# A change to a kernel

A Trainium2 kernel in raw Bass. Each change is traced through the code before it is run; then its result is given, and at the end why.

## The inputs

From the reference program:

~~~python
kernel_name = 'mk_decoder_postln_d4_seqx_r8_a9c818'
~~~

The reference program's inputs, by name, type and shape:

~~~text
x: float32 [16, 64, 128]
ctx_1024: float32 [16, 64, 128]
mask_BxSx1_ff1: float32 [16, 64, 1]
mask_BxS2_bk0: bool [16, 64]
mask_SxS2_bk1: bool [64, 64]
mask_Bx1xSxS2_ik1: int32 [16, 1, 64, 64]
L0_attn_Wq_w: float32 [128, 128]
L0_attn_Wq_b: float32 [128]
L0_attn_Wk_w: float32 [128, 128]
L0_attn_Wk_b: float32 [128]
L0_attn_Wv_w: float32 [128, 128]
L0_attn_Wv_b: float32 [128]
L0_attn_Wo_w: float32 [128, 128]
L0_attn_Wo_b: float32 [128]
L0_attn_Ww_w: float32 [16, 128]
L0_attn_Ww_b: float32 [16]
L0_attn_Wr_w: float32 [16, 128]
L0_attn_Wr_b: float32 [16]
L0_xattn_WQ: float32 [128, 128]
L0_xattn_bQ: float32 [128]
L0_xattn_WK: float32 [128, 128]
L0_xattn_bK: float32 [128]
L0_xattn_WV: float32 [128, 128]
L0_xattn_bV: float32 [128]
L0_xattn_WO: float32 [128, 128]
L0_xattn_bO: float32 [128]
L0_ffn_wqkv: float32 [2, 128, 1536]
L0_ffn_q_scale: float32 [2, 64]
L0_ffn_k_scale: float32 [2, 64]
L0_ffn_wo: float32 [2, 512, 128]
L0_ffn_ln_g: float32 [2, 128]
L0_ffn_ln_b: float32 [2, 128]
L0_ffn_w1: float32 [2, 128, 682]
L0_ffn_b1: float32 [2, 682]
L0_ffn_w2: float32 [2, 341, 128]
L0_ffn_b2: float32 [2, 128]
L1_attn_W_qkv: float32 [384, 128]
L1_xattn_Wq: float32 [128, 128]
L1_xattn_bq: float32 [128]
L1_xattn_Wk: float32 [128, 128]
L1_xattn_bk: float32 [128]
L1_xattn_Wv: float32 [128, 128]
L1_xattn_bv: float32 [128]
L1_xattn_Wo: float32 [128, 128]
L1_xattn_bo: float32 [128]
L1_ffn_scores: float32 [512, 8]
L1_ffn_expert_weights: float32 [512, 2]
L1_ffn_top_experts: int32 [512, 2]
L1_ffn_w1: float32 [128, 1024]
L1_ffn_w2: float32 [1024, 128]
L2_attn_W_in: float32 [128, 128]
L2_attn_b_in: float32 [128]
L2_attn_W_out: float32 [128, 128]
L2_attn_b_out: float32 [128]
L2_attn_decay: float32 []
L2_attn_mix: float32 []
L2_xattn_Wqkv: float32 [128, 384]
L2_xattn_bqkv: float32 [384]
L2_xattn_Wo: float32 [128, 128]
L2_xattn_bo: float32 [128]
L2_ffn_w_router: float32 [16, 128]
L2_ffn_gate_up_proj: float32 [16, 128, 512]
L2_ffn_down_proj: float32 [16, 256, 128]
L2_ffn_w_gate: float32 [256, 128]
L2_ffn_w_up: float32 [256, 128]
L2_ffn_w_down: float32 [128, 256]
L3_attn_W_q: float32 [128, 128]
L3_attn_W_k: float32 [128, 128]
L3_attn_W_v: float32 [128, 128]
L3_attn_W_o: float32 [128, 128]
L3_attn_b_o: float32 [128]
L3_attn_rel_emb: float32 [511, 8]
L3_xattn_Wq: float32 [128, 128]
L3_xattn_Wk: float32 [128, 128]
L3_xattn_Wv: float32 [128, 128]
L3_xattn_Wo: float32 [128, 128]
L3_ffn_Wg: float32 [8, 128]
L3_ffn_W1: float32 [8, 128, 512]
L3_ffn_b1: float32 [8, 512]
L3_ffn_W2: float32 [8, 512, 128]
L3_ffn_b2: float32 [8, 128]
~~~

## The kernel

This version passes the check below. Parts that the changes do not touch are left out, as marked.

~~~python
from contextlib import ExitStack
import numpy as np
import concourse.bass as bass
from concourse import mybir
ALU = mybir.AluOpType
ACT = mybir.ActivationFunctionType
F32 = mybir.dt.float32
I32 = mybir.dt.int32
U8 = mybir.dt.uint8
BF16 = mybir.dt.bfloat16
AX = mybir.AxisListType
P = 128
B, S = 16, 64
TOK = B * S
HALF = TOK // 2
NB = HALF // S
NT = HALF // P
MT = 2 * NT
MB = 2 * NB
# ... lines 20 to 24 left out
NE3, NF3 = 8, 512
ATT = ["x0", "a1", "x1", "x2", "a3", "x3"]
FIRST = [("Aw", 416), ("Ab", 416), ("ident", 128), ("blocks", 128), ("seq_of", 8), ("neghalf", 1)]
REST = [("Ao", 128), ("Abo", 128), ("par16", 2), ("par32", 2), ("pair16", 8), ("pair32", 16),
        ("causal", 64), ("down16", 16), ("down8", 8), ("cosq", 64), ("sinq", 64),
# ... lines 30 to 33 left out
for _l in range(2):
    REST += [(f"f{_l}.b1a", 3), (f"f{_l}.b1g", 3), (f"f{_l}.b2", 1), (f"f{_l}.g", 1), (f"f{_l}.b", 1),
# ... lines 36 to 42 stand in the diff
    EARLY += [(f"f{_l}.wqkv", 1536), (f"f{_l}.wo", 512), (f"f{_l}.w1", 2 * HID), (f"f{_l}.w2", 384)]
EARLY += [("g.w1", 1024), ("g.w2", 1024)]
# ... lines 45 to 60 left out
        for lag, step in enumerate(steps):
# ... lines 62 to 64 left out
LOCAL_BANK = {"q": (6,), "k": (1,), "tq": (5,), "tk": (4,), "sc": (3,), "v": (3,), "tp": (7,), "va": (0, 2), "out":
# ... lines 66 to 108 left out
def local_plan():
    rows, queue = {}, {}
# ... lines 111 to 120 left out
    for _ in rows:
        found = {}
        for step, ns in queue.items():
# ... lines 124 to 140 left out
        rank, start, n, step = min(picks, key=lambda p: p[1])
        engine, name = step.split(".")
        us, _, freed = rows[n, step]
# ... lines 144 to 147 left out
            for b in LOCAL_BANK[name]:
                held[b] = freed
# ... lines 150 to 156 stand in the diff
CHAIN_BANK = {"k": 4, "v": 7, "q": 4, "tu0": 3, "tu1": 3, "va0": 6, "va1": 7, "fo": 5, "y": 2, "x": 5, "in": 7, "up0":
              5, "up1": 2, "dn": 4, "lg": 0, "rk": 6}
CHAIN_RANK = {"pe.sc": 2.5, "pe.v": 9.5, "pe.tu": -5.0, "pe.rel": -11.0, "dve.mix": 6.0, "act.ex": 11.5, "pe.va": 3.0,
              "pe.y": -2.5, "pe.x": -0.5, "dve.re": 5.5, "pool.xb": 19.5, "dve.on": 0.5, "act.k": -9.0, "act.o": -8.0,
              "dve.v": -10.5, "pe.up": -13.0, "pool.ce": -1.0, "act.pt": -4.0, "pe.fo": -3.5, "act.up": 4.5,
              "act.rel": -2.0, "pe.in": -12.0, "act.in": 9.5, "pool.kv": -1.0, "act.q": -8.0, "act.x": -2.0,
              "act.out": -7.5, "pe.dn": -3.0, "dve.scan": -6.5, "pe.q": -1.5, "pe.k": -2.0, "dve.fi": -9.5, "pool.rs":
              2.0, "dve.sc": -6.5, "pe.lg": -2.5, "dve.e1": 1.5, "pe.rk": 5.0, "dve.e2": 14.0, "dve.sl": 10.5,
# ... lines 165 to 183 left out
def chain_rows(name, t, s_):
    rows = []
    if name in ATT:
        src = [] if name[0] == "x" else ["x"]
        if name == "x3":
            rows += [("pool.kv", 0, []), ("pe.q", 0, ["x"]), ("act.q", 0, ["pe.q"])]
        else:
            rows += [("pe.k", 0, src), ("act.k", 0, ["pe.k"]), ("pool.kv", 0, ["act.k"])]
# ... lines 192 to 198 stand in the diff
            if name not in ("a1", "x1"):
                rows.append(("pool.ce", h, ["dve.sc"]))
            rows += [("act.ex", h, ["dve.sc" if name in ("a1", "x1") else "pool.ce"]), ("pe.tu", h, ["act.ex"]),
                     ("act.pt", h, ["pe.tu"])]
        rows += [("pe.va", 0, ["act.pt", "dve.v"]), ("dve.on", 0, ["pe.va"])]
        if name == "x2" and s_ == 0:
            return rows
        rows += [("pe.fo", 0, ["dve.on"]), ("act.o", 0, ["pe.fo"]), ("pe.y", 0, ["act.o"])]
    elif name == "ema":
        rows += [("dve.mix", 0, ["x"]), ("pe.in", 0, ["dve.mix"]), ("act.in", 0, ["pe.in"]), ("dve.scan", 0, ["act.in"]),
                 ("pe.y", 0, ["dve.scan"])]
    elif name != "gelu" or t < NT:
        rows.append(("pe.y", 0, ["g"] if name == "gelu" else []))
    if name in BIASED:
        rows.append(("pool.xb", 0, ["normed"]))
    return rows + [("dve.re", 0, ["pe.y"] * (name != "gelu" or t < NT) + ["pool.xb"] * (name in BIASED) + ["x"] * (name == "gelu")),
                   ("pool.rs", 0, ["dve.re"]), ("dve.fi", 0, ["pool.rs"]), ("pe.x", 0, ["dve.fi"]), ("act.x", 0, ["pe.x"])]
# ... lines 216 to 222 stand in the diff
def tile_order(stages):
    own = [(k, name, t) for k, name in enumerate(stages) if name != "g" for t in range(MT)]
# ... lines 225 to 292 left out
    for _ in jobs:
# ... lines 294 to 341 left out
WIDE3 = 2 * NF3 + 4
# ... lines 343 to 347 left out
def decoder(nc, small, early, xperm, xtok, ctxT, mrow, mcol, mtok, pad_rows, att_rows, ik_rows, exw,
# ... lines 349 to 351 left out
    n_first = sum(n for _, n in FIRST)
    RAWS, VS_WIDE, VS_NARROW = 3, 6, 4
    slots_x = nc.dram_tensor("slots_x", (BLOCKS * P, P + 1), F32, kind="Internal").ap()
    back_y = nc.dram_tensor("back_y", (TOK + BLOCKS * P, P), F32, kind="Internal").ap()
# ... lines 356 to 362 stand in the diff
        def sem(name):
            return ctx.enter_context(nc.semaphore(name))
        loaded = width - len(ATT) * P
        W = sb("W", [P, loaded])
        big = sb("big", [P, 12288])
# ... lines 368 to 373 left out
        HT = sb("HT", [P, MB, S])
        CT = sb("CT", [P, TOK])
        Q = sb("Q", [P, VS_WIDE, 2, P])
        VX = sb("VX", [P, VS_WIDE, 16, 9])
        VX32 = sb("VX32", [P, VS_NARROW, 32, 5])
# ... lines 379 to 384 left out
        OB = sb("OB", [P, 4, P])
        WO = sb("WO", [P, len(ATT), P])
        oT = sb("oT", [P, 2, P])
# ... lines 388 to 393 stand in the diff
        mixed = sb("mixed", [P, 3, P])
        x2b = sb("x2b", [P, 2])
# ... lines 396 to 400 left out
        BV = sb("BV", [P, 3, P])
# ... lines 402 to 417 left out
        zero = sb("zero", [P, P])
# ... lines 419 to 438 left out
        def w(name, a=0, b=None):
            o, n = at[name]
            return W[:, o + a:o + (n if b is None else b)]
# ... lines 442 to 457 left out
        before = PM[:, :, :, :].rearrange("p a b q -> p (a b q)")[:, 0:(BLOCKS + 1) * NE2].rearrange("p (j e) -> p j e", e=NE2)
# ... lines 459 to 470 left out
        def room(a, n, pattern, **k):
            return big[:, a:a + n].rearrange(pattern, **k)
# ... lines 473 to 479 left out
        SS = room(2112, 64, "p (j n) -> p j n", j=2)
        SG = room(2176, 64, "p (j n) -> p j n", j=2)
        QK = room(2304, 512, "p (j n) -> p j n", j=2)
        VW = room(2816, 256, "p (j n) -> p j n", j=2)
        VJ = room(3072, 1024, "p (j s n) -> p j s n", j=2, s=4)
        AM = room(5120, 1024, "p (j s n) -> p j s n", j=2, s=8)
        QTp = room(7168, 256, "p (j n) -> p j n", j=2)
        first_w = [cap[:, i].rearrange("p b k -> p (b k)")[:, 0:WIDE2] for i in range(2)] + [
# ... lines 488 to 493 stand in the diff
                    Q[:, :, :, :].rearrange("p a c q -> p (a c q)")[:, 0:2 * NF3]]
        XK = [VX32[:, :, :, :].rearrange("p a h d -> p (a h d)")[:, 0:EARLY3 * (P + 1)].rearrange("p (t n) -> p t n", t=EARLY3),
              HT[:, :, :].rearrange("p b k -> p (b k)")[:, 0:EARLY3 * (P + 1)].rearrange("p (t n) -> p t n", t=EARLY3)]
# ... lines 497 to 506 left out
        first_in, rest_in, masks_in, f0_in, f1_in, g_in, e2_in, e3_in, wo_in = (sem(n) for n in (
# ... lines 508 to 511 left out
        dve_link, act_link, pool_link = sem("dve_link"), sem("act_link"), sem("pool_link")
        pool_init, init_dve, mixed_ready, mixed_full, quad_ready, masked = (sem(n) for n in (
# ... lines 514 to 517 left out
        z_ready, ss0_ready, vw_ready, am_ready, vj_ready = (sem(n) for n in (
            "z_ready", "ss0_ready", "vw_ready", "am_ready", "vj_ready"))
        q_full, v_full, k_full, scored, turned, valued, folded, y_full, x_turned, inner_full, rel_full = (sem(n) for n in (
            "q_full", "v_full", "k_full", "scored", "turned", "valued", "folded", "y_full", "x_turned", "inner_full", "rel_full"))
        q_split, k_copied, k_split, exped, pt_ready, o_ready, xt_ready, ht_ready, inner_ready, rel_ready = (sem(n) for n in (
# ... lines 523 to 552 left out
        xg_in = [sem(f"xg_in{i}") for i in range(2)]
        xg3_in = [(xg_in[0], 16), (xg_in[1], 16 * (len(BATCHES) - 1)), (f0_in, 16), (f1_in, 16), (g_in, 16), (token_in, 16)]
# ... lines 555 to 560 stand in the diff
            "x1": dict(i=2, heads=16, scale=8 ** -0.5, mask=None, ctx=True),
            "x2": dict(i=3, heads=32, scale=4 ** -0.5, mask=1, ctx=True),
            "a3": dict(i=4, heads=16, scale=8 ** -0.5, mask="rel", ctx=False),
# ... lines 564 to 570 left out
        def tile(ap, t):
            return ap[:, t * P:(t + 1) * P]
# ... lines 573 to 588 left out
        def q_slot(name, t):
            return heads_at[name, t] % VS_WIDE
        def values_of(name, t):
            if name == "x2":
                return VX32[:, t % VS_NARROW], 5
            if name == "x3":
                return (values3[:, t] if t < MT - 1 else vx7[:, :, :]), 9
            return VX[:, wide_at[name, t] % VS_WIDE], 9
        def bc(ap, shape, dim):
            return ap.unsqueeze(dim).to_broadcast(shape)
        def numbers(row, n, top, engine):
            return list(nc.values_load_multi_w_load_instructions(row[0:1, 0:n], engines=[engine], min_val=0, max_val=top,
# ... lines 601 to 606 stand in the diff
        def whole(work):
            for _ in work:
                pass
        def woven(engine, chain, first_ffn):
            layers, after = first_ffn(), chain(1)
            for step, name, t, h in chain(0):
                if name == "x0":
                    for _ in range(LOCAL_HEAD[engine].get((step, t), 0)):
# ... lines 615 to 622 left out
        def _(sp):
            sp.dma_start(W[:, 0:n_first], small[:, 0:n_first]).then_inc(first_in, 16)
            sp.dma_start(XP, xperm).then_inc(first_in, 16)
            sp.dma_start(W[:, n_first:], small[:, n_first:loaded]).then_inc(rest_in, 16)
            for b in range(2):
                r = slice(b * S, (b + 1) * S)
                for dst, rows_ in ((cap[:, 0, 0:MT], mrow), (m_pad, pad_rows), (m_ik, ik_rows)):
                    sp.dma_start(dst[r], rows_.rearrange("p (t b) k -> p t b k", b=2)[r, :, b, :]).then_inc(masks_in, 16)
# ... lines 631 to 645 left out
            a1, a2 = eat["f1.wqkv"][0], eat["g.w1"][0]
            sp.wait_ge(ot_stored, 8)
# ... lines 648 to 656 stand in the diff
                         allow_slow_non_contiguous=True).then_inc(e3_in, 16)
            sp.dma_start(slots_x[:, P:P + 1].rearrange("(i p) n -> p i n", p=P), token_of[:, :].unsqueeze(2),
                         allow_slow_non_contiguous=True).then_inc(e2_in, 16)
# ... lines 660 to 664 left out
            def slots_in(slots, blocks):
                for i, (a, b) in enumerate(BATCHES):
                    rows = pr[:, :, :, :, :].rearrange("p z i b k -> p (z i) (b k)")
                    home = rows[:, a:b, :] if b <= 16 else sm[:, 0:2, :].rearrange("p z (i n) -> p (z i) n", n=P)[:, a - 16:b - 16, :]
                    sp.dma_start(home, slots[a * P:b * P, 0:P].rearrange("(i p) n -> p i n", p=P)).then_inc(xg_in[min(i, 1)], 16)
                sp.dma_start(token_of[:, 0:blocks].unsqueeze(2), slots[:, P:P + 1].rearrange("(i p) n -> p i n", p=P),
                             allow_slow_non_contiguous=True).then_inc(token_in, 16)
            sp.wait_ge(scattered, 16 * MT)
            slots_in(slots_x, BLOCKS)
            sp.wait_ge(y_stored, 16 * BLOCKS)
# ... lines 675 to 692 stand in the diff
                sp.dma_start(e3_w[:, e:e + 4, 0:NF3], e3w1[e:e + 4].rearrange("e p n -> p e n")).then_inc(e3_in, 16)
                for c in range(4):
# ... lines 695 to 723 left out
        def _(pe):
            due = Tally()
            hold = {}
            def fill(b, used_by):
                if b in hold:
                    pe.wait_ge(*hold[b])
                hold[b] = (used_by, due(used_by))
                return bank[b]
# ... lines 732 to 734 left out
            for step, g in lagged(MIX0, 8):
# ... lines 736 to 739 left out
                if step == "state":
                    pe.wait_ge(vw_ready, due(vw_ready))
                    pe.transpose(fill(2, qT_ready)[:, 0:P], QK[:, j, 0:P], ident).then_inc(qT_full, 1)
                    pe.wait_ge(vj_ready, due(vj_ready))
# ... lines 744 to 751 left out
                if step == "mix":
# ... lines 753 to 760 left out
                    if g == 1:
                        pe.wait_ge(mixed_ready, 1)
# ... lines 763 to 790 left out
            def chain(part):
                at_ = {}
# ... lines 793 to 796 left out
                for step, name, u, t, s_, h in planned[part]["pe"]:
# ... lines 798 to 801 left out
                    if a:
# ... lines 803 to 805 left out
                        own_q = Q[:, q_slot(name, t), :, :]
# ... lines 807 to 810 left out
                    if step == "in":
                        pe.wait_ge(inp_ready, due(inp_ready))
                        mm(fill(BK["in"], inner_ready)[:, 0:P], w("ema.in"), tile(YF, t), start=True, stop=True).then_inc(inner_full, 1)
                    if step == "y" and not a:
# ... lines 815 to 829 left out
                        elif name == "ema":
                            pe.wait_ge(ema_ready, due(ema_ready))
                            mm(ps[:, 0:P], tile(G[:, 1, :], t % 4), w("ema.out"), start=True, stop=True).then_inc(y_full, 1)
                        else:
                            pe.transpose(ps[:, 0:P], tile(YF, t), ident).then_inc(y_full, 1)
                    if step in ("k", "v"):
                        if a["ctx"]:
                            pe.wait_ge(masks_in, MASKS_IN)
                        else:
                            pe.wait_ge(xt_ready, at_["x", t])
                    if step == "k":
                        mm(fill(BK["k"], k_copied)[:, 0:P], w(f"{name}.k") if wide else mixed[:, 2, :], tile(src, t), start=True,
                           stop=True).then_inc(k_full, 1)
                        at_["k", u] = due(k_split)
                    if step == "v":
                        values(fill(BK["v"], v_split), tile(src, t), w(f"{name}.v"), wide).then_inc(v_full, 1)
                        at_["v", t] = due.now(v_split)
                    if step == "q":
                        pe.wait_ge(xt_ready, at_["x", t])
                        mm(fill(BK["q"], q_split)[:, 0:P], w(f"{name}.q") if wide else mixed[:, 1, :], tile(XT, t), start=True,
# ... lines 850 to 859 stand in the diff
                        freed = {None: centered, "rel": rel_added}.get(a["mask"], capped)
                        ps = [fill(r, freed) for r in range(2)]
                        for c in range(2):
                            for b in range(2):
                                for r in range(2):
                                    rows, m = slice(r * S, (r + 1) * S), slice(b * S, (b + 1) * S)
# ... lines 866 to 877 left out
                    if step == "va":
                        pe.wait_ge(pt_ready, at_["p", u])
                        pe.wait_ge(v_split, at_["v", t])
# ... lines 881 to 890 left out
                    if step == "fo":
                        pe.wait_ge(on_ready, at_["on", t])
                        pe.transpose(fill(BK["fo"], o_ready)[:, 0:P], OB[:, heads_at[name, t] % 4, :], ident).then_inc(folded, 1)
                        at_["o", t] = due.now(o_ready)
                    if step == "y" and a:
                        pe.wait_ge(o_ready, at_["o", t])
# ... lines 897 to 1047 left out
            def top1_ffn():
                logits("e2.r", NE2, range(MT - 1, MT))
                def shared_up(hh, c, part):
                    b = (2 if part else 4) + c
                    mm(fill(b, mid_ready if part else silu_ready)[:, :], w("e2.u" if part else "e2.g", c * P, (c + 1) * P),
                       half(XT, hh), start=True, stop=True).then_inc(up_mid if part else gate_mid, 1)
# ... lines 1054 to 1142 left out
            pe.wait_ge(pool_init, 4)
# ... lines 1144 to 1149 left out
        def _(act):
# ... lines 1151 to 1172 left out
            def shifted_out(t, b):
# ... lines 1174 to 1176 left out
                act.copy(HT[S:P, 2 * t:2 * t + 2, 1:S], src[S:P, :, 0:S - 1]).then_inc(ht_ready, 1)
            def chain(part):
                for step, name, u, t, s_, h in planned[part]["act"]:
# ... lines 1180 to 1186 left out
                    if step == "in":
                        act.wait_ge(inner_full, due(inner_full))
                        act.activation(tile(G[:, 0, :], t % 4), bank[BK["in"]][:, 0:P], ACT.Relu, bias=w("ema.bin")).then_inc(inner_ready, 1)
# ... lines 1190 to 1193 left out
                    if step == "q":
# ... lines 1195 to 1198 left out
                        last.then_inc(q_split, 1)
                    if step == "rel":
                        for b in (2 * t, 2 * t + 1):
                            act.wait_ge(rel_full, b + 1)
                            if b >= 4:
                                act.wait_ge(rel_stored[b % 2], 16 * ((b - 4) // 2 + 1))
                            act.copy(G[:, b % 4, :], bank[6 + b % 2][:, :]).then_inc(rel_ready, 1)
# ... lines 1206 to 1210 left out
                    if step == "pt":
                        act.wait_ge(turned, due(turned))
                        act.copy(pT[:, u % 2, 4 * h:4 * h + 4, :],
                                 bank[BK[f"tu{h}"]][:, :].rearrange("p (h n) -> p h n", h=4)).then_inc(pt_ready, 1)
# ... lines 1215 to 1230 left out
            def first_ffn():
                act.wait_ge(zeroed, 1)
                exps = False
                for step, l, t, n in local["act"]:
# ... lines 1235 to 1296 left out
                    if step == "dn":
                        act.wait_ge(down_full, n + 1)
                        act.activation(tile(YF, t), bank[LOCAL_BANK["dn"][0]][:, 0:P], ACT.Identity,
                                       bias=w(f"f{l}.b2")).then_inc(yf_ready, 1)
# ... lines 1301 to 1306 left out
            def top1_ffn():
# ... lines 1308 to 1311 left out
                def fetch(j):
                    if j >= 4:
                        act.wait_ge(block_full, j - 3)
                    act.copy(first_w[j % 4], big[:, bass.ds(start[j], WIDE2)]).then_inc(first_staged, 1)
# ... lines 1316 to 1380 left out
        def _(dve):
            due = Tally()
            def link(ins):
                ins.then_inc(dve_link, 1)
                dve.wait_ge(dve_link, due(dve_link))
            tt, ts, stt = dve.tensor_tensor, dve.tensor_scalar, dve.scalar_tensor_tensor
            def turned_weights():
                dve.wait_ge(rest_in, 16)
# ... lines 1389 to 1391 left out
                last.then_inc(mixed_ready, 1)
# ... lines 1393 to 1398 left out
            def value_bias():
                dve.wait_ge(rest_in, 16)
                for i, name in enumerate(BIASED_V):
                    wide = att[name]["heads"] == 16
                    rows_ = w(f"{name}.bv").rearrange("p (r e n) -> p r e n", r=2 if wide else 4, e=2)
                    for e in range(2):
                        own = slice(e * S, (e + 1) * S)
                        dst = BV[own, i, :].rearrange("p (b r n) -> p b r n", b=2, r=2 if wide else 4)
                        for b in range(2):
                            last = dve.tensor_copy(dst[:, b], rows_[own, :, e, :])
                link(last)
            def rel_rows():
                for e in range(2):
# ... lines 1412 to 1418 stand in the diff
                link(dve.memset(next_token[:, S:S + 1], 0.0))
            def fading():
                link(dve.memset(fade[:, :, :], 1.0))
                link(dve.memset(fade[:, :, 0:1], 0.0))
                link(ts(fade[:, :, :], fade[:, :, :], w("decay"), None, ALU.mult))
                ts(omix[:, :], w("mix"), -1.0, 1.0, ALU.mult, ALU.add).then_inc(init_dve, 1)
            def mask_x0():
# ... lines 1426 to 1430 left out
                ts(c0, c0, BIG, None, ALU.add).then_inc(masked, 1)
            def mask_x2():
# ... lines 1433 to 1435 left out
                ts(c1, c1, -1e9 / att["x2"]["scale"], None, ALU.add).then_inc(masked, 1)
            def mask_x3():
                link(ts(cap3, m_ik[:, :, :], 0.0, BIG, ALU.not_equal, ALU.mult))
                ts(cap3, cap3, -1e9 / att["x3"]["scale"], None, ALU.add).then_inc(masked, 1)
# ... lines 1440 to 1467 left out
            for step, g in lagged(MIX0, 8):
                j = g % 2
                if step == "project":
# ... lines 1471 to 1478 left out
                    ts(SS[:, j, :], SS[:, j, :], 1e-24, None, ALU.max).then_inc(ss0_ready, 1)
                if step == "scale":
                    dve.wait_ge(rn0_ready, g + 1)
                    if g >= 2:
                        dve.wait_ge(vj_ready, g - 1)
# ... lines 1484 to 1490 left out
                    tt(VW[:, j, :].rearrange("p (h d) -> p h d", d=8),
                       Z[:, j, 256:384].rearrange("p (h d) -> p h d", d=8),
                       bc(SG[:, j, 0:16], [P, 16, 8], 2), ALU.mult).then_inc(vw_ready, 1)
                if step == "state":
                    if g >= 2:
                        dve.wait_ge(mix_full, g - 1)
                    for h in range(2):
                        dve.wait_ge(state_full, 2 * g + h + 1)
                        tt(AM[:, j, 4 * h:4 * h + 4, :], bank[STATE_BANK[j][h]][:, 0:4 * S].rearrange("p (s n) -> p s n", s=4),
                           bc(w("blocks", 0, S), [P, 4, S], 1), ALU.mult).then_inc(am_ready, 1)
# ... lines 1501 to 1508 left out
            def finish(src, t, first=0, r=None):
                i = first + (t if r is None else r) % 4
                ts(X[:, t, :], src, mv[:, i, 0:1], rstd[:, i, :], ALU.subtract, ALU.mult).then_inc(x_ready, 1)
# ... lines 1512 to 1515 left out
            def chain(part):
                used = {}
                xt_at = {}
                for step, name, u, t, s_, h in planned[part]["dve"]:
# ... lines 1520 to 1525 left out
                    if step == "mix":
# ... lines 1527 to 1530 left out
                        stt(y[:, :, 1:S], x[:, :, 0:S - 1], omix[:, :], y[:, :, 1:S], ALU.mult, ALU.add).then_inc(inp_ready, 1)
# ... lines 1532 to 1535 left out
                    if step == "v":
# ... lines 1537 to 1542 left out
                        if name in BIASED_V:
                            tt(V[:, :, 0:d], v, BV[:, BIASED_V.index(name), :].rearrange("p (h d) -> p h d", d=d), ALU.add).then_inc(v_split, 1)
                        else:
                            dve.tensor_copy(V[:, :, 0:d], v).then_inc(v_split, 1)
                    if step == "sc":
# ... lines 1548 to 1551 left out
                        for b in (h,):
# ... lines 1553 to 1555 left out
                            sc = bank[b][:, :].rearrange("p (h k) -> p h k", h=8)
                            dst = sm[:, slot, :].rearrange("p (h k) -> p h k", h=8)
                            top = mx[:, slot, :]
                            if a["mask"] is None:
                                link(dve.tensor_reduce(top, sc, AX.X, ALU.max))
                                tt(dst, sc, bc(top, [P, 8, S], 2), ALU.subtract).then_inc(centered, 1)
                                continue
                            if a["mask"] == "rel":
                                for c in range(2):
                                    dve.wait_ge(rel_back[(2 * t + c) % 4], 32 * ((2 * t + c) // 4 + 1))
                                tt(sm[:, slot, :].rearrange("p (b n) -> p b n", b=2),
# ... lines 1567 to 1573 stand in the diff
                            dve.tensor_reduce(top, dst, AX.X, ALU.max).then_inc(mx_ready, 1)
                    if step == "on":
                        lo, hi = BK["va0"], BK["va1"]
                        o = bass.AP(tensor=bank[lo].tensor, offset=bank[lo].offset,
# ... lines 1578 to 1580 left out
                        dst = OB[:, heads_at[name, t] % 4, :].rearrange("p (s e h d) -> p s e h d", e=2, h=8, d=d)[:, s_]
                        tt(dst, o[:, :, :, 0:d], bc(rs[:, u % 2, :, :], [P, 2, 8, d], 3), ALU.mult).then_inc(on_ready, 1)
                    if step == "re":
# ... lines 1584 to 1593 left out
                        if name == "x0":
                            stt(out_, bank[BK["y"]][:, 0:P], m_tok[:, t:t + 1], XB[:, t, :], ALU.mult, ALU.add).then_inc(y_used, 1)
                        elif name == "gelu":
                            dve.wait_ge(ew_ready, 1)
                            stt(out_, bank[BK["y"]][:, 0:P], ew[:, t:t + 1], X[:, t, :], ALU.mult, ALU.add).then_inc(y_used, 1)
# ... lines 1599 to 1619 left out
            def early_first():
# ... lines 1621 to 1624 left out
                stt(l8, one8, -BIG, l8, ALU.mult, ALU.add).then_inc(lg_ready, 1)
# ... lines 1626 to 1640 left out
            def first_ffn():
# ... lines 1642 to 1651 left out
                for step, l, t, n in local["dve"]:
# ... lines 1653 to 1657 left out
                    if step == "r1":
# ... lines 1659 to 1661 left out
                        ts(ss[:, t, :], ss[:, t, :], 1e-24, None, ALU.max).then_inc(ss_ready, 1)
# ... lines 1663 to 1676 left out
                    if step == "mx":
# ... lines 1678 to 1680 left out
                        sc = bank[LOCAL_BANK["sc"][0]][:, :].rearrange("p (h k) -> p h k", h=8)
                        own = sm[:, t % 2, :].rearrange("p (h k) -> p h k", h=8)
                        tt(own, sc, bc(w("causal"), [P, 8, S], 1), ALU.min).then_inc(f_capped, 1)
# ... lines 1684 to 1734 left out
            def top1_ffn():
# ... lines 1736 to 1759 left out
                ts(slot[:, :], col[:, 3, :], -1.0, None, ALU.add).then_inc(slot_ready, 1)
# ... lines 1761 to 1763 left out
                ts(owner[:, :], whose[:, :], float(NE2 - 1), float(WIDE2), ALU.min, ALU.mult).then_inc(slot_ready, 1)
# ... lines 1765 to 1781 left out
                for i in range(BLOCKS + 4):
                    for lag, work in ((4, result), (2, hidden), (0, copied)):
                        if 0 <= i - lag < BLOCKS:
# ... lines 1785 to 1791 stand in the diff
                dve.tensor_copy(values3[:, NT:MT - 1, :, 0:8], four(bank[6][:, 0:(NT - 1) * P], NT - 1))
                dve.tensor_copy(vx7[:, :, 0:8], bank[6][:, (NT - 1) * P:].rearrange("p (h d) -> p h d", d=8)).then_inc(v_split, 1)
            def top2_ffn():
                late = slice(EARLY3, MT)
                l8, one8, two8 = lg[:, late, 0:NE3], hot[:, late, 0, :], hot[:, late, 1, :]
                ts(XK[1][:, :, P].bitcast(I32), XB_id[:, late, P].bitcast(I32), float(TOK + SPARE3), None, ALU.add).then_inc(init_dve, 1)
# ... lines 1798 to 1819 left out
                ts(pad3[:, :], padf[:, :], 1.0, float(P + 1), ALU.add, ALU.mult).then_inc(slot_ready, 1)
# ... lines 1821 to 1835 left out
                ts(first3[:, :], firstf, float(P + 1), None, ALU.mult).then_inc(slot_ready, 1)
# ... lines 1837 to 1846 left out
                def fetch(j):
# ... lines 1848 to 1850 left out
                    dve.tensor_copy(staged_w[j % 3], big[:, bass.ds(start[j], 2 * NF3)]).then_inc(staged, 1)
# ... lines 1852 to 1867 left out
                def add_rows(hh, k):
                    dve.wait_ge(rel_back[2 * hh + k], 32 * MB // 4 + 16)
# ... lines 1870 to 1875 left out
                for hh in range(2):
# ... lines 1877 to 1883 left out
                    ts(rstd[:, own, :], mv[:, own, 1:2], EPS, None, ALU.add).then_inc(var_ready, 1)
                    dve.wait_ge(score_ready, 3 + hh)
                    stt(veps[:, own, :], mv[:, own, 0:1], -1.0, rstd[:, own, :], ALU.mult, ALU.mult).then_inc(rstd_ready, 1)
                    for t in range(NT * hh, NT * hh + NT, 2):
# ... lines 1888 to 1894 stand in the diff
            ts(XK[0][:, :, P].bitcast(I32), XB_id[:, 0:EARLY3, P].bitcast(I32), float(TOK + SPARE3), None, ALU.add)
            whole(chain(2))
            top2_ffn()
        @block.gpsimd
        def _(pool):
            due = Tally()
            def link(ins):
                ins.then_inc(pool_link, 1)
                pool.wait_ge(pool_link, due(pool_link))
# ... lines 1904 to 1910 stand in the diff
            pool.wait_ge(first_in, 32)
            link(tt(half_of[:, :], w("seq_of", 0, 4), w("seq_of", 4, 8), ALU.add))
            for step, g in lagged(MIX0, 8):
                j = g % 2
                if step == "scale":
# ... lines 1916 to 1918 left out
                    tt(VJ[:, j, :, :], bc(VW[:, j, :], [P, 4, P], 1), bc(half_of[:, :], [P, 4, P], 2),
                       ALU.mult).then_inc(vj_ready, 1)
            pool.wait_ge(rest_in, 16)
# ... lines 1922 to 1930 left out
            def chain(part):
                normed = [name for name in CHAINS[part] if name != "g"]
                first = (0, 3 * MT, 8 * MT)[part]
                for step, name, u, t, s_, h in planned[part]["pool"]:
                    if step == "xb":
# ... lines 1936 to 1940 left out
                        if name == "x0":
                            link(ts(XB[:, t, :], w("x0.bo"), m_tok[:, t:t + 1], None, ALU.mult))
                            tt(XB[:, t, :], X[:, t, :], XB[:, t, :], ALU.add).then_inc(xb_ready, 1)
                        else:
# ... lines 1945 to 1950 stand in the diff
                            pool.wait_ge(scored, 2 * MT * 5 + 2 * (t + 5))
                        else:
                            pool.wait_ge(k_copied, due(k_copied))
                        quad = quad16[:, :] if name != "x2" else quad32[:, 4 * s_:4 * s_ + 4]
                        tt(keys(u), bc(KS[:, u % 4, :] if name != "x3" else tile(keys3, t), [P, 4, P], 1), bc(quad, [P, 4, P], 2), ALU.mult).then_inc(k_split, 1)
                    if step == "ce":
# ... lines 1957 to 1959 left out
                        tt(v, v, bc(mx[:, slot, :], [P, 8, S], 2), ALU.subtract).then_inc(pcentered, 1)
# ... lines 1961 to 1969 left out
            def sent(a, b):
                for m in range(a, b):
                    t = m // 2
                    row = XK[t // EARLY3][:, t % EARLY3, :] if m % 2 else XB_id[:, t, :]
                    pool.wait_ge(xs_ready, MT + m + 1)
                    pool.indirect_dma_start(slots3_x, bass.IndirectOffsetOnAxis(ap=slot3[:, m:m + 1], axis=0), row, None).then_inc(scattered, 16)
            def first_ffn():
                var_before = 2 * MT
                for step, l, t, n in local["pool"]:
# ... lines 1979 to 1984 left out
                    if step == "zq":
# ... lines 1986 to 1988 left out
                        tt(zq, zq, bc(rn[:, t, 0:8], [P, 8, S], 2), ALU.mult).then_inc(zr_ready, 1)
                    if step == "zk":
# ... lines 1991 to 1993 left out
                        tt(zk, zk, bc(rn[:, t, 8:16], [P, 8, S], 2), ALU.mult).then_inc(zk_ready, 1)
                    if step == "ce":
                        pool.wait_ge(f_mx, n + 1)
                        v = sm[:, t % 2, :].rearrange("p (h k) -> p h k", h=8)
                        tt(v, v, bc(mx[:, t % 2, :], [P, 8, S], 2), ALU.subtract).then_inc(f_centered, 1)
                    if step == "pn":
                        pool.wait_ge(sum_ready, n + 1)
                        v = PR(t).rearrange("p (g k) -> p g k", g=8)
                        tt(v, v, bc(mx[:, 2 + t % 2, :], [P, 8, S], 2), ALU.mult).then_inc(pn_ready, 1)
# ... lines 2003 to 2011 left out
                tt(ew[:, :].unsqueeze(2), ew2[:, :, 0:1], ew2[:, :, 1:2], ALU.add).then_inc(ew_ready, 1)
# ... lines 2013 to 2029 left out
            pool.memset(vx7[:, :, 8:9], 1.0).then_inc(pool_init, 1)
# ... lines 2031 to 2074 left out
def rows(v):
# ... lines 2076 to 2078 left out
def kernel(**inputs):
# ... lines 2080 to 2088 left out
    qkv1, qkv2, b2 = i["L1_attn_W_qkv"].T, i["L2_xattn_Wqkv"], i["L2_xattn_bqkv"]
# ... lines 2090 to 2102 left out
    fill = np.zeros(3 * P - HID, np.float32)
    for l in range(2):
        b1 = i["L0_ffn_b1"][l]
        w2 = cat([i["L0_ffn_w2"][l], np.zeros((3 * P - HID, P), np.float32)], 0)
        parts.update({
            f"f{l}.b1a": cat([b1[:HID], fill]).reshape(3, P).T, f"f{l}.b1g": cat([b1[HID:], fill]).reshape(3, P).T,
            f"f{l}.b2": i["L0_ffn_b2"][l][:, None], f"f{l}.g": i["L0_ffn_ln_g"][l][:, None],
            f"f{l}.b": i["L0_ffn_ln_b"][l][:, None],
            f"f{l}.qs": rows(i["L0_ffn_q_scale"][l]), f"f{l}.ks": rows(i["L0_ffn_k_scale"][l]),
# ... lines 2112 to 2117 stand in the diff
        "ema.bout": rows(i["L2_attn_b_out"]), "decay": rows(i["L2_attn_decay"]), "mix": rows(i["L2_attn_mix"]),
# ... lines 2119 to 2125 stand in the diff
    two = lambda v: cat([v, v], 0)
    exw = np.zeros((P, 2 * NT, 2), np.float32)
    ew = i["L1_ffn_expert_weights"]
    exw[:, 0:ew.shape[0] // P] = ew.reshape(-1, P, 2).transpose(1, 0, 2)
    arrays = {
        "small": pack(FIRST + REST, parts), "early": pack(EARLY, parts),
        "xperm": x.transpose(2, 1, 0).reshape(P, TOK),
# ... lines 2133 to 2146 left out
        args.append(nc.dram_tensor(n, a.shape, mybir.dt.from_np(a.dtype), kind="ExternalInput").ap())
# ... lines 2148 to 2151 left out
~~~

## The check

Each version is built for the chip and then run in the instruction-level simulator with its race detector on. The run must end, and the outputs must be finite and agree with the reference within bounds. A version can fail by a data race, a semaphore race, a deadlock, NaN or inf, wrong values, a read of memory that it has not written, or a refusal by the build. The simulator fills memory that was never written with NaN and refuses most reads of bytes that still belong to an earlier tile. The race detector takes semaphore waits and drains, with what follows from them, as order. Queue order serves between TensorE's matmuls and transposes, except in the row-tile case below; on another engine it does not order a compute instruction's write after an earlier compute instruction's read, whatever the distance. It also counts as data races, when nothing orders them, two engines on one PSUM bank and 32-partition quadrant, reads included; two matmuls from different row tiles of one tiling mode into one bank and quadrant; and two Pool instructions in which different Q7 cores both read or both write the same 16 partitions, the cores being counted from each operand's start partition. A wait on an engine's compute instruction covers its earlier compute instructions. Most reads of SBUF or PSUM bytes last written under another tensor's name are refused, padding included.

## Change 1, to the kernel above

~~~diff
--- before.py
+++ after.py
@@ -36,7 +36,7 @@
              (f"f{_l}.qs", 64), (f"f{_l}.ks", 64), (f"f{_l}.qsr", 64), (f"f{_l}.ksr", 64)]
 REST += [("ema.in", 128), ("ema.out", 128), ("ema.bin", 1), ("ema.bout", 128),
          ("decay", 1), ("mix", 1), ("e2.r", 16), ("e2.g", 256), ("e2.u", 256), ("e2.d", 256),
-         ("e3.r", 8), ("e3.b1", 32), ("e3.b2", 128), ("rel", 64)]
+         ("e3.r", 8), ("e3.b1", 32), ("e3.b2", 128), ("rel", 64), ("spot", 2 * 64), ("ahead", 64)]
 REST += [(f"{_a}.o", 128) for _a in ATT]
 EARLY = []
 for _l in range(2):
@@ -150,7 +150,7 @@
         out[engine].append((name, n // MT, n % MT, n))
     return out, max(end.values())
 CHAIN_US = {"pe.k": 0.36, "act.k": 0.3, "pool.kv": 1.05, "pe.v": 0.36, "dve.v": 0.4, "pe.q": 0.36, "act.q": 0.92, "pe.rel": 1.0, "act.rel": 1.3,
-            "dma.rel": 6.0, "pe.sc": 0.95, "dve.sc": 1.4, "pool.ce": 1.05, "act.ex": 0.65, "pe.tu": 0.5, "act.pt": 0.6,
+            "dma.rel": 6.0, "pool.rq": 0.6, "pe.sc": 0.95, "dve.sc": 1.4, "pool.ce": 1.05, "act.ex": 0.65, "pe.tu": 0.5, "act.pt": 0.6,
             "pe.va": 0.95, "dve.on": 0.5, "pe.fo": 0.2, "act.o": 0.3, "pe.y": 0.25, "dve.re": 0.95, "pool.rs": 0.9,
             "dve.fi": 0.2, "pe.x": 0.25, "act.x": 0.3, "pool.xb": 0.4, "dve.mix": 0.75, "pe.in": 0.36, "act.in": 0.4,
             "dve.scan": 0.45, "pe.lg": 0.45, "act.lg": 0.25, "dve.e1": 1.6, "dve.e2": 1.8, "pe.rk": 0.6, "dve.sl": 0.9, "pe.up": 0.65, "act.up": 0.65, "pe.dn": 0.65, "act.out": 0.65}
@@ -192,7 +192,7 @@
             if s_ == 0:
                 rows += [("pe.v", 0, src), ("dve.v", 0, ["pe.v"]), ("pe.q", 0, ["x"]), ("act.q", 0, ["pe.q"])]
         if name == "a3":
-            rows += [("pe.rel", 0, ["act.q"]), ("act.rel", 0, ["pe.rel"]), ("dma.rel", 0, ["act.rel"])]
+            rows += [("pool.rq", 0, ["act.q"]), ("pe.rel", 0, ["pool.rq"]), ("act.rel", 0, ["pe.rel"]), ("dma.rel", 0, ["act.rel"])]
         rows.append(("pe.sc", 0, ["pool.kv", "act.q"]))
         for h in range(2):
             rows.append(("dve.sc", h, ["pe.sc"] + ["dma.rel"] * (name == "a3")))
@@ -216,7 +216,7 @@
 CHAIN_RINGS = [
     ("pe.k", "pe.sc", 4, 4), ("pool.kv", "pe.sc", 4, 4), ("dve.sc", "act.ex", 4, 4), ("act.ex", "act.pt", 4, 4), ("pe.tu", "pe.va", 2, 2), ("pe.q", "pe.sc", 6, 6),
     ("pe.v", "pe.va", 6, 4), ("pe.va", "pe.fo", 4, 2), ("pe.fo", "pe.y", 2, 2), ("dve.re", "dve.fi", 4, 4),
-    ("dve.mix", "dve.scan", 4, 4), ("pe.in", "ema.y", 4, 4), ("act.rel", "dma.rel", 2, 2), ("dma.rel", "a3.sc", 2, 2)]
+    ("dve.mix", "dve.scan", 4, 4), ("pe.in", "ema.y", 4, 4), ("act.rel", "dma.rel", 2, 2), ("dma.rel", "a3.sc", 2, 2), ("pool.rq", "pe.rel", 2, 2)]
 def place(name, t):
     at = MIDDLE_AT[name]
     return at[0] if name == "g" else at[t // NT] + (2 if name == "x2" else 1) * (t % NT)
@@ -356,7 +356,7 @@
     slots3_flat = nc.dram_tensor("slots3_x", (ROWS3 * (P + 1),), F32, kind="Internal").ap()
     slots3_x = slots3_flat.rearrange("(r n) -> r n", n=P + 1)
     back3_y = nc.dram_tensor("back3_y", (2 * TOK + SPARE3, P), F32, kind="Internal").ap()
-    scratch = nc.dram_tensor("rel_scratch", (MB, P * 512), F32, kind="Internal")
+    scratch = nc.dram_tensor("rel_scratch", (MB, P * 513), F32, kind="Internal")
     with ExitStack() as ctx:
         def sb(name, shape, dt=F32):
             return ctx.enter_context(nc.sbuf_tensor(name, shape, dt))
@@ -388,6 +388,7 @@
         cap = sb("cap", [P, 2, MB, S])
         KS = sb("KS", [P, 4, P])
         relp = sb("relp", [P, 8, S])
+        beyond = sb("beyond", [P, MB])
         bqm = sb("bqm", [P, 6, 2])
         quad16 = sb("quad16", [P, 4])
         quad32 = sb("quad32", [P, 8])
@@ -488,6 +489,9 @@
             Q[:, :, :, :].rearrange("p a c q -> p (a c q)")[:, i * WIDE2:(i + 1) * WIDE2] for i in range(2)]
         e2_w = room(0, NE2 * WIDE2, "p (e n) -> p e n", e=NE2)
         e3_w = room(0, NE3 * WIDE3, "p (e n) -> p e n", e=NE3)
+        relc = room(NE3 * WIDE3, 2 * 512, "p (c h k) -> p c h k", c=2, h=8)
+        RQ = room(NE3 * WIDE3 + 2 * 512, 2 * 256, "p (j c b s) -> p j c b s", j=2, c=2, b=2)
+        early_keys = room(NE3 * WIDE3 + 3 * 512, 2 * S, "p (c k) -> p c k", c=2)
         keys3 = cap[:, 0].rearrange("p b k -> p (b k)")
         values3 = cap[:, 1].rearrange("p b k -> p (b k)")[:, 0:(MT - 1) * 144].rearrange("p (t h d) -> p t h d", h=16, d=9)
         staged_w = [cap[:, 0].rearrange("p b k -> p (b k)"), cap[:, 1].rearrange("p b k -> p (b k)"),
@@ -555,6 +559,7 @@
         b2_full, h3_full, staged = (sem(n) for n in ("b2_full", "h3_full", "staged"))
         h3_ready = sem("h3_ready")
         acc_ready, row_added = (sem(n) for n in ("acc_ready", "row_added"))
+        beyond_in, relc_ready, rq_ready = rest_in, mixed_ready, vj_ready
         att = {
             "x0": dict(i=0, heads=16, scale=P ** -0.5, mask=0, ctx=True),
             "a1": dict(i=1, heads=16, scale=8 ** -0.5, mask=None, ctx=False),
@@ -601,6 +606,9 @@
                                                                  skip_runtime_bounds_check_because="held in range where it is formed")[1])
         local = local_plan()[0]
         planned = [chain_plan(stages)[0] for stages in CHAINS]
+        def q_count(name, t):
+            queries = [(n, i) for part in planned for s, n, _, i, _, _ in part["act"] if s == "q"]
+            return queries.index((name, t)) + 1
         def order_in(engine, step, n):
             both = [(s, i) for s, _, _, i in local[engine] if s in (("st", "fr") if engine == "dve" else ("st", "fs"))]
             return both.index((step, n)) + 1
@@ -648,9 +656,12 @@
             sp.dma_start(big[:, 0:a1], early[:, 0:a1]).then_inc(f0_in, 16)
             sp.dma_start(big[:, a1:a2], early[:, a1:a2]).then_inc(f1_in, 16)
             sp.dma_start(big[:, a2:ewidth], early[:, a2:ewidth]).then_inc(g_in, 16)
-            sp.wait_ge(pool_init, 4)
+            sp.wait_ge(pool_init, 5)
             sp.dma_start(slots_x[:, 0:P].rearrange("(i p) n -> p i n", p=P), bc(zero[:, :], [P, BLOCKS, P], 1)).then_inc(e2_in, 16)
             sp.dma_start(slots3_x[NE3 * REGION3:, 0:P].rearrange("(i p) n -> p i n", p=P), bc(zero[:, :], [P, BLOCKS3, P], 1)).then_inc(e3_in, 16)
+            sp.wait_ge(rest_in, 16)
+            sp.dma_start(scratch.ap().rearrange("m (p n) -> p m n", n=513)[:, :, 512:513], beyond[:, :].unsqueeze(2),
+                         allow_slow_non_contiguous=True).then_inc(beyond_in, 16)
             sp.wait_ge(gelu_done, 1)
             sp.wait_ge(x_ready, 5 * MT + 1)
             sp.dma_start(slots3_x[NE3 * REGION3:, P:P + 1].rearrange("(i p) n -> p i n", p=P), token_of[:, 0:BLOCKS3].unsqueeze(2),
@@ -675,18 +686,19 @@
             for hh in range(2):
                 sp.dma_start(X1[:, NT * hh:NT * hh + NT, :],
                              back_y[HALF * hh:HALF * (hh + 1), :].rearrange("(t p) n -> p t n", p=P)).then_inc(gathered, 16)
+            sp.wait_ge(beyond_in, 32)
             for t in range(MT):
                 for b in (2 * t, 2 * t + 1):
                     sp.wait_ge(rel_ready, b + 1)
-                    sp.dma_start(scratch.ap()[b].rearrange("(p n) -> p n", n=512),
+                    sp.dma_start(scratch.ap()[b].rearrange("(p n) -> p n", n=513)[:, 0:512],
                                  G[:, b % 4, :]).then_inc(rel_stored[b % 2], 16)
                 for b in (2 * t, 2 * t + 1):
                     sp.wait_ge(rel_stored[b % 2], 16 * (t + 1))
                     if b >= 4:
                         sp.wait_ge(rel_added, 2 * (t - 1))
                     for c in range(2):
-                        skew = bass.AP(tensor=scratch, offset=b * P * 512 + c * S * 512 + S - 1,
-                                       ap=[[511, S], [1, 512]])
+                        skew = bass.AP(tensor=scratch, offset=b * P * 513 + c * S * 513 + S - 1,
+                                       ap=[[512, S], [1, 512]])
                         sp.dma_start(RB[b % 4][c * S:(c + 1) * S, :], skew).then_inc(rel_back[b % 4], 16)
             sp.wait_ge(block_full, BLOCKS)
             for e in range(0, NE3, 4):
@@ -850,10 +862,11 @@
                            stop=True).then_inc(q_full, 1)
                         at_["q", t] = due.now(q_split)
                     if step == "rel":
-                        pe.wait_ge(q_split, at_["q", t])
+                        pe.wait_ge(rq_ready, 8 + t + 1)
+                        pe.wait_ge(relc_ready, 2)
                         for c in range(2):
-                            mm(fill(6 + c, rel_ready)[:, :], own_q[:, c, :],
-                               relp[:, :, :].rearrange("p h k -> p (h k)"), start=True, stop=True).then_inc(rel_full, 1)
+                            mm(fill(6 + c, rel_ready)[:, :], RQ[:, t % 2, c, :, :].rearrange("p b s -> p (b s)"),
+                               relc[:, c, :, :].rearrange("p h k -> p (h k)"), start=True, stop=True).then_inc(rel_full, 1)
                     if step == "sc":
                         pe.wait_ge(q_split, at_["q", t])
                         pe.wait_ge(k_split, at_["k3", t] if name == "x3" else at_["k", u])
@@ -1412,7 +1425,13 @@
                     pair = w("pair16").rearrange("p (r e i) -> p e r i", r=2, e=2)[:, e]
                     last = tt(relp[:, :, :].rearrange("p (r i e) k -> p e r i k", r=2, e=2)[:, e],
                               w("rel").unsqueeze(1).unsqueeze(1).to_broadcast([P, 2, 2, S]), bc(pair, [P, 2, 2, S], 3), ALU.mult)
-                return last
+                for c in range(2):
+                    last = ts(early_keys[:, c, :], w("ahead"), w("par16", 1 - c, 2 - c), None, ALU.mult)
+                link(last)
+                for c in range(2):
+                    last = stt(relc[:, c, :, :], relp[:, :, :], w("par16", c, c + 1), bc(early_keys[:, c, :], [P, 8, S], 1),
+                               ALU.mult, ALU.add)
+                last.then_inc(relc_ready, 1)
             def token_shift():
                 dve.tensor_copy(next_token[:, 1:P], w("ident", 0, P - 1))
                 link(dve.memset(next_token[:, 0:1], 0.0))
@@ -1567,7 +1586,6 @@
                                    bank[b][:, :].rearrange("p (b n) -> p b n", b=2),
                                    RBs[t % 2][:, :, b * 256:(b + 1) * 256], ALU.add).then_inc(rel_added, 1)
                                 dve.wait_ge(rel_added, due(rel_added))
-                                link(tt(dst, dst, bc(w("causal"), [P, 8, S], 1), ALU.min))
                             else:
                                 tt(dst, sc, bc(CAPS[a["mask"]][:, t, :], [P, 8, S], 1), ALU.min).then_inc(capped, 1)
                                 dve.wait_ge(capped, due(capped))
@@ -1785,7 +1803,7 @@
                             work(i - lag)
             def context3():
                 four = lambda v, n: v.rearrange("p (t h d) -> p t h d", t=n, d=8)
-                dve.wait_ge(pool_init, 5)
+                dve.wait_ge(pool_init, 6)
                 dve.wait_ge(v_full, due(v_full))
                 dve.tensor_copy(values3[:, 0:NT, :, 0:8], four(bank[2][:, :], NT)).then_inc(v_split, 1)
                 dve.wait_ge(v_full, due(v_full))
@@ -1888,7 +1906,7 @@
                         ts(X[:, t, :], total_y[:, t, :], mv[:, t, 0:1], rstd[:, t, :], ALU.subtract, ALU.mult).then_inc(x_ready, 1)
             woven("dve", chain, first_ffn)
             top1_ffn()
-            link(rel_rows())
+            rel_rows()
             mask_x3()
             context3()
             dve.memset(newrow[:, 1:NE2:2, 0:1], 1.0).then_inc(init_dve, 1)
@@ -1904,7 +1922,7 @@
             tt, ts = pool.tensor_tensor, pool.tensor_scalar
             power = w("neghalf")
             n_init = 0
-            for v, number in ((VX[:, :, :, 8:9], 1.0), (VX32[:, :, :, 4:5], 1.0), (HT[:, :, 0:1], 0.0), (zero[:, :], 0.0)):
+            for v, number in ((VX[:, :, :, 8:9], 1.0), (VX32[:, :, :, 4:5], 1.0), (HT[:, :, 0:1], 0.0), (zero[:, :], 0.0), (beyond[:, :], -1e30)):
                 pool.memset(v, number).then_inc(pool_init, 1)
             pool.memset(QM[:, :, :, :, :], 0.0)
             pool.memset(ON[:, :, :, :], 0.0).then_inc(zeroed, 1)
@@ -1945,6 +1963,12 @@
                             b = w("Abo") if name == "a0" else w("ema.bout") if name == "ema" else X1[:, t, :] if name == "top1" else w(
                                 f"{name}.bo")
                             tt(XB[:, t, :], X[:, t, :], b, ALU.add).then_inc(xb_ready if name in ATT else xtail_ready, 1)
+                    if step == "rq":
+                        if t >= 2:
+                            pool.wait_ge(rel_full, 2 * (t - 1))
+                        pool.wait_ge(q_split, q_count(name, t))
+                        tt(RQ[:, t % 2, :, :, :], Q[:, q_slot(name, t), :, :].rearrange("p c (b s) -> p c b s", b=2),
+                           bc(w("spot").rearrange("p (c s) -> p c s", c=2), [P, 2, 2, S], 2), ALU.add).then_inc(rq_ready, 1)
                     if step == "kv":
                         if name == "x3":
                             pool.wait_ge(k_copied, due.now(k_copied))
@@ -2112,6 +2136,10 @@
             f"f{l}.qsr": rows(i["L0_ffn_q_scale"][l][swap]), f"f{l}.ksr": rows(i["L0_ffn_k_scale"][l][swap]),
             f"f{l}.wqkv": i["L0_ffn_wqkv"][l], f"f{l}.wo": chunks(i["L0_ffn_wo"][l]), f"f{l}.w1": i["L0_ffn_w1"][l],
             f"f{l}.w2": chunks(w2)})
+    p_ = np.arange(P)
+    row = p_ // 16 * 8 + p_ % 8
+    spot = (row[:, None] == np.arange(S)[None, :])[:, None, :] & (p_[:, None] // 8 % 2 != np.arange(2)[None, :])[:, :, None]
+    ahead = np.where(np.arange(S)[None, :] < S - 1 - row[:, None], -1e30, 0.0)
     parts.update({
         "g.w1": i["L1_ffn_w1"], "g.w2": chunks(i["L1_ffn_w2"]),
         "ema.in": i["L2_attn_W_in"].T, "ema.out": i["L2_attn_W_out"].T, "ema.bin": i["L2_attn_b_in"][:, None],
@@ -2119,7 +2147,7 @@
         "e2.r": i["L2_ffn_w_router"].T, "e2.g": i["L2_ffn_w_gate"].T, "e2.u": i["L2_ffn_w_up"].T,
         "e2.d": chunks(i["L2_ffn_w_down"].T), "e3.r": i["L3_ffn_Wg"].T,
         "e3.b1": i["L3_ffn_b1"].reshape(NE3 * 4, P).T, "e3.b2": i["L3_ffn_b2"],
-        "rel": np.tile(i["L3_attn_rel_emb"][0:S].T, (16, 1)),
+        "rel": np.tile(i["L3_attn_rel_emb"][0:S].T, (16, 1)), "spot": spot.reshape(P, 2 * S), "ahead": ahead,
     })
     x = i["x"]
     mask = i["mask_BxSx1_ff1"].reshape(B, S)
~~~

### Trace

1. Hunks in order.
- REST gains "spot" (128 columns) and "ahead" (64). W grows by 192 floats, ahead of the `.o` columns.
- CHAIN_US, chain_rows and CHAIN_RINGS gain `pool.rq` between act.q and pe.rel, ring depth 2.
- `rel_scratch` row pitch goes from 512 to 513. New `beyond` [P, 16].
- Views of `big`: relc, RQ, early_keys.
- Aliases: beyond_in = rest_in, relc_ready = mixed_ready, rq_ready = vj_ready. `q_count` is added.
- SP: pool_init 5, a DMA of `beyond` into column 512, a wait for 32, and the skew read with step 512.
- PE rel reads RQ and relc. DVE rel_rows builds relc. The causal `min` goes. pool_init 5 becomes 6. `link(rel_rows())` becomes `rel_rows()`.
- Pool: a fifth memset and the step "rq". Host: spot and ahead.

2. Ranges in `big`. WIDE3 = 2*512+4 = 1028, so e3_w is 0..8224. relc is 8224..9248, RQ 9248..9760, early_keys 9760..9888, all under 12288. The element counts are 1024 = 2*8*64, 512 = 2*2*2*64 and 128 = 2*64. The e3 DMAs stay below 8224, so they do not touch the new views. The old weights `e2_w` may reach these bytes.

3. Does DVE overwrite e2 weights that ACT still reads? ACT reads `big[:, bass.ds(start[j], WIDE2)]` and increments first_staged. DVE reaches rel_rows only after `top1_ffn()`, whose last `result` handles block BLOCKS-1. That block's output comes from PE matmuls on the staged weights. The PE lines are left out; the order holds if PE waits for `first_staged` of the last fetch before those matmuls. Pool's RQ write waits on `q_split` from ACT's a3 q, issued after all of ACT's fetches; a wait on an ACT instruction covers its earlier ones. Other rooms above 8224 during part 2 are not printed.

4. rel_rows. relp is written by two tt, early_keys by two ts, then `link(last)` waits on dve_link. The Trainium skill says that DVE's DRAIN does not make a same-engine read-after-write safe; this wait does, and it covers the relp writes too. Then two stt write relc[:, 0] and relc[:, 1], the second with `then_inc(relc_ready, 1)`. PE waits for relc_ready 2. mixed_ready was incremented once by turned_weights on the same engine, and PE's earlier wait is for 1. The count agrees. Dropping the outer link leaves nobody on DVE reading relc. Operands: in0 [P,8,64], scalar [P,1], in1 a broadcast, all in SBUF from partition 0; legal.

5. vj_ready. Pool increments it once per g in "scale", g = 0..7, so 8 in all. rq for t makes it 9+t. PE waits `8 + t + 1`: t=0 gives 9, t=3 gives 12, t=7 gives 16. PE's `due(vj_ready)` ends at 8, and DVE waits at most g-1 = 6. All increments are Pool's, so no wait can be met by the wrong one, given tiles in rising order, which the existing `rel_full, b + 1` also requires.

6. rest_in. `sp.wait_ge(rest_in, 16)` precedes the new DMA, so its +16 starts only from a complete 16. Waiters at 16 cannot be met by a mixture. The wait for 32 precedes the skew reads. The Trainium skill warns about two DMAs in flight on one semaphore; here the first has landed before the second is issued.

7. pool_init. The memsets are VX, VX32, HT, zero, beyond (1..5), then vx7 (6). SP waits 5 before reading zero and beyond. PE's unchanged `pool_init, 4` still covers the first four. DVE's 6 covers vx7. Any waits in unseen lines for 4 or less keep their meaning.

8. RQ traffic. Pool waits `rel_full, 2 * (t - 1)` for t>=2: t=2 wants 2 (rel of tile 0 is two matmuls), t=7 wants 12 (tiles 0..5). Slot t%2 is therefore free. `q_count` indexes the ACT q steps over all parts, with tuple fields (step, name, u, t, s_, h), the same order that ACT unpacks; q occurs once per tile since x2 adds it only for s_ == 0. Could act.q reuse a Q slot (six later) before Pool has read it? PE rel(t) waits for rq(t), and ACT's own "rel" of t waits for rel_full. With score banks freed by rel_added, sc(t+1) already needs tile t's rel path. The plan puts q six heads later well behind it. ACT's waits at q are left out, so some doubt stays.

9. The matmul values. row = p//16*8 + p%8 takes each 0..63 once within either parity of p//8. spot[p,c,s] is 1 where row == s and the parity differs from c. Q[:, c] must be zero on that parity; relp is nonzero for both members of a pair, so the old product already needed this. The output at (b,s),(h,k) is Q·relp over parity c plus ahead[row=s, k]. ahead is -1e30 for k < 63-s. One nonzero product of 1 and -1e30 stays finite, and 0*-1e30 is zero.

10. The skew. Row r, element h*64+k reads column 63-r+h*64+k of pitch 513. For k<=r the column within head h is k+63-r >= 63-r, unmasked and the right one. For k>r it falls to head h+1, column k-r-1 <= 62-r, masked. For h=7: k=r+1 reads column 512, beyond. k=r+2 reads row r+1, column 0, and in general k-r-2 <= 61-r, below 63-(r+1) = 62-r, masked. r=62 ends at 512, r=63 at 511, so nothing leaves the half. Every future key receives -1e30, so removing the `min` keeps causality; exp gives 0.

11. The removed link. The add still has `dve.wait_ge(rel_added, ...)` directly before `tensor_reduce`, so dst is ordered. The reduced mx includes the diagonal, which is finite.

12. Scratch DMA: beyond [P,16,1] goes to [p, m, 1], shapes equal, 2048 elements, far under the descriptor limit. Stores touch columns 0..511, disjoint from it.

13. Scheduling. A `pool.rq` entry is not added to CHAIN_RANK, and its lookup is unseen, as is pack's cast of float64 ahead and bool spot. The plan respects the new dependency and ring, and the code's waits match them, so no cycle appears. SBUF grows by 768 + 64 bytes; the total cannot be formed.

14. Weighing. No fault is established. The riskiest access is the skewed read that now carries the mask; the wait for beyond_in 32 and the `ahead` bound close it. Left over are the unseen rooms of `big`, SBUF space and the re-planned order. The forecast is a pass.

Verdict before the run: it passes the check (chance of passing: 80 in 100).

### Result

The version passed the check.

## Why change 1 passed

A near version failed with a data race:

~~~text
RaceCondition: Single-core race (core 0)
READ(big) without proper synchronization with prior op WRITE(big) which is DVE instruction #1083, but this READ is only synchronized with DVE instructions through #1082.
Prior Instruction I-12450 : DVE TensorScalarPtr out=[dt.float32@big_set+9760:[[12288, 128], [1, 64]]] in=[dt.float32@W_set+7638:[[7702, 128], [1, 64]], dt.float32@W_set+1354:[[7702, 128], [1, 1]]] op0=AluOpType.mult reverse0=False op1=AluOpType.bypass reverse1=False apply_transpose=False is_tensor_scalar_addr=False is_scalar_tensor_tensor=False is_tensor_tensor_scan=False negate_second_output=False 
[cut]
~~~

From that version to this one:

~~~diff
--- before.py
+++ after.py
@@ -1427,5 +1427,5 @@
                               w("rel").unsqueeze(1).unsqueeze(1).to_broadcast([P, 2, 2, S]), bc(pair, [P, 2, 2, S], 3), ALU.mult)
                 for c in range(2):
-                    ts(early_keys[:, c, :], w("ahead"), w("par16", 1 - c, 2 - c), None, ALU.mult)
+                    last = ts(early_keys[:, c, :], w("ahead"), w("par16", 1 - c, 2 - c), None, ALU.mult)
                 link(last)
                 for c in range(2):
~~~

The version holds because `link(last)` in `rel_rows` waits on the instruction that last wrote what the next two read. The `stt` calls that form relc take `relp` as one input and a broadcast of `early_keys[:, c, :]` as another. With `last = ts(early_keys[:, c, :], ...)`, the increment of `dve_link` sits on the second `ts`. The wait therefore covers both `ts` writes and the earlier `relp` writes.

In the near version the loop called `ts` without the assignment. `last` still named the final `tt` into `relp`, so the increment sat on an instruction before the new writes. The message fits: the prior write is DVE #1083 at `big_set+9760`, the start of `early_keys` (8 * 1028 + 3 * 512 = 9760), and the read is synchronised only through #1082, so #1082 is likely the last `tt`. The read's own instruction is cut from the message; it is likely the first `stt`.

The rule comes from the check, which does not take DVE queue order for this read after a write, and from the message. The Trainium skill's VectorE page agrees: DRAIN does not make a same-engine read-after-write safe. It measured stale reads only with certain shapes, and this pair on a chip is not run.

The trace in hindsight. Step 4 decided it. It saw that `link(last)` follows both `ts` writes and said the wait "covers the relp writes too". The near run shows that the increment must sit after the `ts` writes, and the pass agrees that one wait there covers `relp` as well. Step 14 ranked the skewed read as riskiest, while the near run broke at step 4's link.

Recounted: the views at 8224, 9248 and 9760; vj_ready at 9 to 16; the rel_full waits of 2 and 12; column 512 for k = r + 1; growth of 768 + 64 bytes.

Steps 3, 8 and 13 rested on left-out lines: PE's part in the last fetch, ACT's waits at q, other users of `big`, the missing rank of `pool.rq`, and space. The pass settles these for this build and in the simulator only.

To carry over. When a change adds same-engine DVE writes between a producer and a shared `link(last)`, check that `last` is rebound to the newest write that the next instruction reads; a wait on an older instruction leaves the newer ones unordered.
